# A change to a kernel

A Trainium2 kernel in Tile for eight cores. Each change is traced through the code before it is run; then its result is given, and at the end why.

## The reference

~~~python
import numpy as np
import jax
import jax.numpy as jnp
def _softmax(x, axis=-1):
    return jax.nn.softmax(x, axis=axis)
def _gelu(x):
    return jax.nn.gelu(x, approximate=True)
def _silu(x):
    return jax.nn.silu(x)
def _sigmoid(x):
    return jax.nn.sigmoid(x)
def _layernorm(x, axis=-1, eps=1e-05):
    m = jnp.mean(x, axis=axis, keepdims=True)
    v = jnp.var(x, axis=axis, keepdims=True)
    return (x - m) / jnp.sqrt(v + eps)
def _scatter_add(tgt, idx, src, axis=0):
    return tgt.at[idx].add(src)
def _segment_sum(src, seg, n):
    return jax.ops.segment_sum(src, seg, n)
kernel_name = 'mk_seq_preln_d1_jaxref_r2_728c2d'
def setup_float32(seed: int=0):
    np.random.seed(seed)
    _w = jnp.asarray
    def _L0_attn_setup():
        import jax, jax.numpy as jnp
        import numpy as np
        FP32_EPS = 1.1920929e-07
        def rms_norm(x):
            return x * jax.lax.rsqrt(jnp.mean(x * x, axis=-1, keepdims=True) + FP32_EPS)
        key = jax.random.key(0)
        k1, k2, k3, k4 = jax.random.split(key, 4)
        n_embd, n_qkv = (512, 512)
        B, T = (4, 4096)
        def casted_init(k, out_f, in_f):
            s = 3.0 ** 0.5 * in_f ** (-0.5)
            return jax.random.uniform(k, (out_f, in_f), jnp.float32, -s, s)
        return {'x': jax.random.normal(k1, (B, T, n_embd), jnp.float32), 'w_qkv': casted_init(k2, 3 * n_qkv, n_embd), 'w_swiglu': casted_init(k3, 2 * n_embd, n_qkv), 'w_out': casted_init(k4, n_embd, n_embd)}
    _L0_attn_in = _L0_attn_setup()
    def _L0_ffn_setup():
        import jax, jax.numpy as jnp
        import numpy as np
        E = 8
        K = 2
        B, S, H = (4, 1024, 512)
        key = jax.random.key(0)
        k1, k2, k3 = jax.random.split(key, 3)
        hidden_states = jax.random.normal(k1, (B, S, H), dtype=jnp.float32)
        weight = jax.random.normal(k2, (E, H, H), dtype=jnp.float32) * 0.02
        bias = jnp.zeros((E, H), dtype=jnp.float32)
        router_weight = jax.random.normal(k3, (E, H), dtype=jnp.float32) * 0.01
        router_bias = jnp.zeros((E,), dtype=jnp.float32)
        return {'hidden_states': hidden_states, 'weight': weight, 'bias': bias, 'router_weight': router_weight, 'router_bias': router_bias}
    _L0_ffn_in = _L0_ffn_setup()
    _d = {'L0_attn_x': _L0_attn_in['x'], 'L0_attn_w_qkv': _L0_attn_in['w_qkv'], 'L0_attn_w_swiglu': _L0_attn_in['w_swiglu'], 'L0_attn_w_out': _L0_attn_in['w_out'], 'L0_ffn_weight': _L0_ffn_in['weight'], 'L0_ffn_bias': _L0_ffn_in['bias'], 'L0_ffn_router_weight': _L0_ffn_in['router_weight'], 'L0_ffn_router_bias': _L0_ffn_in['router_bias']}
    _x0 = _d['L0_attn_x']
    _d['L0_attn_x'] = jax.random.normal(jax.random.fold_in(jax.random.key(0), 1), (8, 1024, 512), dtype=_x0.dtype)
    del _x0
    return _d
def reference_float32(L0_attn_x, L0_attn_w_qkv, L0_attn_w_swiglu, L0_attn_w_out, L0_ffn_weight, L0_ffn_bias, L0_ffn_router_weight, L0_ffn_router_bias):
    def _L0_attn_ref(x, w_qkv, w_swiglu, w_out):
        import jax, jax.numpy as jnp
        import numpy as np
        FP32_EPS = 1.1920929e-07
        def rms_norm(x):
            return x * jax.lax.rsqrt(jnp.mean(x * x, axis=-1, keepdims=True) + FP32_EPS)
        qkv = jnp.einsum('btd,ed->bte', rms_norm(x), w_qkv)
        q, k, v = jnp.split(qkv, 3, axis=-1)
        q = rms_norm(q)
        k = rms_norm(k)
        w = jnp.exp(k)
        kv = w * v
        w = jnp.cumsum(w, axis=1)
        kv = jnp.cumsum(kv, axis=1)
        y = kv / (w + 1e-06)
        y = jax.nn.sigmoid(q) * y
        uv = jnp.einsum('bte,fe->btf', y, w_swiglu)
        u, g = jnp.split(uv, 2, axis=-1)
        return x + jnp.einsum('btd,ed->bte', u * jax.nn.silu(g), w_out)
    def _L0_ffn_ref(hidden_states, weight, bias, router_weight, router_bias):
        import jax, jax.numpy as jnp
        import numpy as np
        E = 8
        K = 2
        B, S, H = (4, 1024, 512)
        b, s, h = hidden_states.shape
        flat = hidden_states.reshape(b * s, h)
        logits = flat @ router_weight.T + router_bias
        scores = jax.nn.softmax(logits, axis=-1)
        _, topk_idx = jax.lax.top_k(scores, K)
        y = jnp.einsum('th,ehk->tek', flat, weight) + bias[None]
        sel = jnp.take_along_axis(y, topk_idx[:, :, None], axis=1)
        out = sel.sum(axis=1).reshape(b, s, h)
        return out
    x = L0_attn_x
    x = x + _L0_attn_ref(_layernorm(x, axis=-1), L0_attn_w_qkv, L0_attn_w_swiglu, L0_attn_w_out)
    x = x + _L0_ffn_ref(_layernorm(x, axis=-1), L0_ffn_weight, L0_ffn_bias, L0_ffn_router_weight, L0_ffn_router_bias)
    return x
_drawn_inputs = setup_float32
def setup_float32(seed=0):
    import zlib
    import numpy as np
    out = dict(_drawn_inputs(seed))
    spreads = {'L0_ffn_bias': (0.0, 0.1), 'L0_ffn_router_bias': (0.0, 0.1)}
    factors = {'L0_attn_w_qkv': 2.906}
    for name, (base, spread) in spreads.items():
        noise = np.random.default_rng([zlib.crc32(name.encode()), seed]).standard_normal(out[name].shape)
        drawn = base * np.exp(spread * noise) if base else spread * noise
        out[name] = jnp.asarray(drawn.astype(out[name].dtype))
    for name, factor in factors.items():
        out[name] = (out[name] * factor).astype(out[name].dtype)
    return out
def setup_inputs():
    return {k: jnp.asarray(v).astype(jnp.bfloat16) for k, v in setup_float32(0).items()}
def reference(**inputs):
    out = reference_float32(**{k: v.astype(jnp.float32) for k, v in inputs.items()})
    return jax.tree.map(lambda v: v.astype(jnp.bfloat16), out)
~~~

## The kernel

This version passes the check below. Parts that the changes do not touch are left out, as marked.

~~~python
import numpy as np
import ml_dtypes
from concourse import bass, mybir
from contextlib import ExitStack
BF = mybir.dt.bfloat16
F32 = mybir.dt.float32
U32 = mybir.dt.uint32
ACT = mybir.ActivationFunctionType
ALU = mybir.AluOpType
ET = mybir.EngineType
D = 512
# ... lines 12 to 17 stand in the diff
LAT = 0.2
def input_shard_spec():
    return {"L0_attn_x": (("core_a", "core_b", "hbm"), None, None)}
class Plan:
    def __init__(self, caps):
        self.caps = caps
        self.ops = []
        self.last_w = {}
        self.readers = {}
        self.tag = {}
        self.users = {}
    def op(self, eng, dur, fn, r=(), w=(), alloc=(), prio=0.0, after=0.0):
        i = len(self.ops)
        deps = set()
        for key, tag in alloc:
            self.tag[key] = tag
        for k in r:
            deps.update(self.last_w.get(k, ()))
        for k in w:
            deps.update(self.last_w.get(k, ()))
            deps.update(self.readers.get(k, ()))
        for k in w:
            self.last_w[k] = [i]
            self.readers[k] = []
        for k in r:
            self.readers.setdefault(k, []).append(i)
        for k in set(r) | set(w):
            self.users[k] = self.users.get(k, 0) + 1
        deps.discard(i)
        self.ops.append(dict(eng=eng, dur=dur, fn=fn, deps=deps, keys=set(r) | set(w), alloc=[k for k, _ in alloc], prio=prio, after=after))
        return i
    def order(self):
        ops = self.ops
        n = len(ops)
        fin = [None] * n
        left = [len(o["deps"]) for o in ops]
        succ = [[] for _ in range(n)]
        for i, o in enumerate(ops):
            for d in o["deps"]:
                succ[d].append(i)
        free = {t: [0.0] * c for t, c in self.caps.items()}
        users = dict(self.users)
        lastuse = {}
        eng = {}
        ready = [i for i in range(n) if left[i] == 0]
        seq = []
        while ready:
            best = None
            for i in ready:
                o = ops[i]
                s = max(eng.get(o["eng"], 0.0), o["after"])
                for d in o["deps"]:
                    s = max(s, fin[d] + (LAT if ops[d]["eng"] != o["eng"] else 0.0))
                need = {}
                ok = True
                for k in o["alloc"]:
                    t = self.tag[k]
                    j = need.get(t, 0)
                    need[t] = j + 1
                    f = sorted(free[t])
                    if j >= len(f):
                        ok = False
                        break
                    s = max(s, f[j] + LAT)
                if not ok:
                    continue
# ... lines 84 to 90 stand in the diff
            e = s + o["dur"]
            fin[i] = e
            eng[o["eng"]] = e
            for k in o["alloc"]:
                f = free[self.tag[k]]
                f.remove(min(f))
            for k in o["keys"]:
                lastuse[k] = max(lastuse.get(k, 0.0), e)
                users[k] -= 1
                if users[k] == 0 and k in self.tag:
                    free[self.tag[k]].append(lastuse[k])
            seq.append((s, i))
            for j in succ[i]:
                left[j] -= 1
                if left[j] == 0:
                    ready.append(j)
        assert len(seq) == n
        return [i for _, i in sorted(seq, key=lambda z: z[0])]
def kernel(tc, ins, outs):
    nc = tc.nc
    x_d = ins["L0_attn_x"]
    wqkv_d = ins["L0_attn_w_qkv"]
    wsw_d = ins["L0_attn_w_swiglu"]
    wo_d = ins["L0_attn_w_out"]
    we_d = ins["L0_ffn_weight"]
    be_d = ins["L0_ffn_bias"]
    rw_d = ins["L0_ffn_router_weight"]
    rb_d = ins["L0_ffn_router_bias"]
    out = outs[0]
    p = np.arange(128)
    ident_np = np.eye(128, dtype=np.float32)
    tri_np = (p[:, None] <= p[None, :]).astype(np.float32)
    cst_np = np.concatenate([ident_np, tri_np, 1.0 - tri_np, np.ones((128, 128), np.float32)], axis=1).astype(ml_dtypes.bfloat16)
    sel_np = np.zeros((8, 8, 128), np.float32)
# ... lines 125 to 131 stand in the diff
        b = np.float32(np.asarray(e1).astype(ml_dtypes.bfloat16))
        rows.append(b)
        e1 = np.float32(e1 - b)
    eps_np = np.tile(np.array(rows, np.float32)[:, None], (1, 512)).astype(ml_dtypes.bfloat16)
    cst_d = nc.inline_tensor(cst_np)
# ... lines 137 to 144 stand in the diff
        sp = st.enter_context(tc.sbuf_pool(name="small", bufs=4))
# ... lines 146 to 174 stand in the diff
        xr = x_d[0].rearrange("(t p) d -> p t d", p=128)
        out_r = out[:, :, :].rearrange("r (t p) d -> t p r d", p=128)
# ... lines 177 to 197 stand in the diff
        def wt(key, shape, dt):
            tag = key[0]
            T[key] = wp.tile(shape, dt, name=tag, tag=tag, bufs=CAPS[tag])
            return T[key]
        def ps(key, shape, dt):
            tag = P.tag[key]
            T[key] = pp.tile(shape, dt, name=tag, tag=tag, bufs=CAPS[tag])
            return T[key]
        V, S, G, PE = nc.vector, nc.scalar, nc.gpsimd, nc.tensor
        def small(key, shape, dt=F32, bufs=4):
            T[key] = sp.tile(shape, dt, name=key[0], tag=key[0], bufs=bufs)
            return T[key]
        def cost(e, n, x=1.0):
            return {"A": 0.19 + n * 0.000833, "D": 0.075 + n * 0.00104 * x, "G": 0.12 + n * 0.0017 * x, "P": n * COL}[e]
        def transposes(key, src, rows=128):
            t = ps(key, [128, KC, rows], BF)
            idn = ident if rows == 128 else ident[0:rows, 0:rows]
            for k in range(KC):
                PE.transpose(t[:, k, :], src(k), idn)
        def wtrans(nm, src, rows, scale, eng, dst, sem, after, prio):
            key = ("trw", nm)
            idn = ident if rows == 128 else ident[0:rows, 0:rows]
            def tr():
# ... lines 221 to 236 stand in the diff
        def rsq_ops(o, i, tmp, eps, r, w, prio, n):
            P.op("D", 0.1, lambda: V.tensor_scalar(tmp(), i(), eps, None, ALU.add), r=r, w=[(w, "t")], prio=prio)
            P.op("G", 0.5 + 0.17 * n, lambda: G.tensor_tensor(o(), tmp(), mhalf[:, 0:n], ALU.pow), r=[(w, "t")], w=[w], prio=prio)
        def stats(t0, t1, after, prio):
            n = t1 - t0
            mv = cp.tile([128, n, 2], F32, name=f"mv{t0}")
            s = cp.tile([128, 7, n], F32, name=f"st{t0}")
            for t in range(t0, t1):
                def f(t=t):
                    bs = sp.tile([128, 6], F32, name="bs", tag="bs")
                    V.bn_stats(bs[:], x_sb[:, t, :])
                    V.bn_aggr(mv[:, t - t0, :], bs[:])
                P.op("D", 0.75, f, w=[("mv", t)], after=after, prio=prio)
            m, v = mv[:, :, 0], mv[:, :, 1]
            rstd, sc, nms, rp1, nmr, tmp, tmp2 = (s[:, i, :] for i in range(7))
            a, b = ("rstd", t0), ("rst2", t0)
            rsq_ops(lambda: rstd, lambda: v, lambda: tmp, LN_EPS, [("mv", t) for t in range(t0, t1)], a, prio, n)
            def f1():
                V.tensor_tensor(tmp2, rstd, rstd, ALU.mult)
                V.tensor_tensor(tmp2, tmp2, v, ALU.mult)
            P.op("D", 0.15, f1, r=[a], w=[("q", t0)], prio=prio)
            rsq_ops(lambda: tmp2, lambda: tmp2, lambda: tmp, RMS_EPS, [("q", t0)], b, prio, n)
            def f2():
                V.tensor_tensor(sc, tmp2, rstd, ALU.mult)
                V.scalar_tensor_tensor(nms, m, -1.0, sc, ALU.mult, ALU.mult)
                V.scalar_tensor_tensor(nmr, m, -1.0, rstd, ALU.mult, ALU.mult)
                V.tensor_scalar(rp1, rstd, 1.0, None, ALU.add)
            P.op("D", 0.3, f2, r=[a, b], w=[("stat", t) for t in range(t0, t1)], prio=prio)
            for t in range(t0, t1):
                C[t] = [z[:, t - t0:t - t0 + 1] for z in (sc, nms, rp1, nmr)]
        cc_box = []
# ... lines 268 to 277 stand in the diff
            def ld(j=j):
                if j == 0:
                    G.dma_start(out=x_sb[:, 4:8], in_=xr[:, 4:8])
                else:
# ... lines 282 to 291 stand in the diff
            def k(nm, *a):
                return (nm, t) + a
            def pr(o):
                return b0 + o
            P.op("G", 1.0, lambda: G.tensor_scalar(xall[:, t, :], x_sb[:, t, :], C[t][2], C[t][3], ALU.mult, ALU.add),
                 r=[("stat", t)], w=[k("x2")], prio=pr(5))
            P.op("D", 0.25, lambda: V.tensor_scalar(wt(k("xn"), [128, D], BF)[:], x_sb[:, t, :], C[t][0], C[t][1], ALU.mult, ALU.add),
                 r=[("stat", t)], w=[k("xn")], alloc=[(k("xn"), "xn")], prio=pr(-3))
            P.op("P", cost("P", 512), lambda: transposes(k("trx"), lambda c: T[k("xn")][:, c * 128:(c + 1) * 128]),
                 r=[k("xn")], w=[k("trx")], alloc=[(k("trx"), "tr")], prio=pr(-2))
            P.op("D", 0.35, lambda: V.tensor_copy(wt(k("xnT"), [128, KC, 128], BF)[:], T[k("trx")][:]),
                 r=[k("trx")], w=[k("xnT")], alloc=[(k("xnT"), "xnT")], prio=pr(-1.5))
            def proj(j):
                pq = ps(k("mm", j), [128, D], F32)
                for c in range(KC):
                    PE.matmul(pq[:].rearrange("p (r f) -> p r f", r=8), lhsT=T[k("xnT")][:, c, :], rhs=wqT[j][:, :, c, :], start=(c == 0), stop=(c == KC - 1))
            def square(j, col):
                junk = wp.tile([128, D], BF, name="junk", tag="junk", bufs=1)
                if j == 1:
                    small(k("ms"), [128, 2])
                S.activation(junk[:], T[k("mm", j)][:], ACT.Square, scale=float(D) ** -0.5, accum_out=T[k("ms")][:, col:col + 1])
            def rr():
                r_ = small(k("rr"), [128, 2])
                S.activation(r_[:], T[k("ms")][:], ACT.Ln, bias=bc[:, 0:1])
                S.activation(r_[:], r_[:], ACT.Exp, scale=-0.5)
            for i, j in enumerate((1, 0)):
                P.op("P", cost("P", 2048), lambda j=j: proj(j), r=[k("xnT")] + [("w", ("q", j))], w=[k("mm", j)],
                     alloc=[(k("mm", j), "mm")], prio=pr(i))
                P.op("A", cost("A", 512) + 0.1, lambda j=j: square(j, j), r=[k("mm", j)], w=[k("ms", j)], prio=pr(1 + i))
            P.op("A", 0.4, rr, r=[k("ms", 0), k("ms", 1)], w=[k("rr")], prio=pr(3))
            P.op("P", cost("P", 2048), lambda: proj(2), r=[k("xnT")] + [("w", ("q", 2))], w=[k("mm", 2)],
                 alloc=[(k("mm", 2), "mm")], prio=pr(2))
            P.op("A", cost("A", 512), lambda: S.activation(wt(k("w"), [128, D], BF)[:], T[k("mm", 1)][:], ACT.Exp, scale=T[k("rr")][:, 1:2]),
                 r=[k("rr"), k("mm", 1)], w=[k("w")], alloc=[(k("w"), "w")], prio=pr(3.5))
            P.op("A", cost("A", 512), lambda: S.activation(wt(k("eq"), [128, D], BF)[:], T[k("mm", 0)][:], ACT.Exp, scale=T[k("rr")][:, 0:1]),
                 r=[k("rr"), k("mm", 0)], w=[k("eq")], alloc=[(k("eq"), "eq")], prio=pr(4))
            P.op("D", cost("D", 512), lambda: V.tensor_tensor(wt(k("kv"), [128, D], BF)[:], T[k("w")][:], T[k("mm", 2)][:], ALU.mult),
                 r=[k("w"), k("mm", 2)], w=[k("kv")], alloc=[(k("kv"), "kv")], prio=pr(4))
            def csum(bank, m, src, first):
                if t == 0 and first:
                    if bank is cw:
                        PE.matmul(cw[:], lhsT=ones[0:3, :], rhs=epsr[:], start=True, stop=True, skip_group_check=True)
                    PE.matmul(bank[:], lhsT=m, rhs=src[:], start=(bank is ckv), stop=True, skip_group_check=True)
                else:
                    PE.matmul(bank[:], lhsT=m, rhs=src[:], start=False, stop=True, skip_group_check=True)
            P.op("P", cost("P", 512), lambda: csum(cw, tri, T[k("w")], True), r=[k("w")], w=["cw"], prio=pr(4.5))
            P.op("P", cost("P", 512), lambda: csum(ckv, tri, T[k("kv")], True), r=[k("kv")], w=["ckv"], prio=pr(5))
            P.op("D", cost("D", 512), lambda: V.scalar_tensor_tensor(wt(k("den"), [128, D], F32)[:], T[k("eq")][:], 1.0, cw[:], ALU.add, ALU.mult),
# ... lines 340 to 342 left out
            P.op("D", cost("D", 512), lambda: V.tensor_tensor(wt(k("y"), [128, D], BF)[:], ckv[:], T[k("den")][:], ALU.mult),
                 r=["ckv", k("den")], w=[k("y")], alloc=[(k("y"), "y")], prio=pr(7))
# ... lines 345 to 349 left out
            P.op("D", 0.35, lambda: V.tensor_copy(wt(k("yT"), [128, KC, 128], BF)[:], T[k("try")][:]),
                 r=[k("try")], w=[k("yT")], alloc=[(k("yT"), "yT")], prio=pr(8))
# ... lines 352 to 360 left out
            P.op("D", 0.35, lambda: V.tensor_scalar(T[k("eg")][:], T[k("eg")][:], 1e18, None, ALU.min), w=[k("eg")], prio=pr(10))
# ... lines 362 to 364 left out
            P.op("D", cost("D", 512), lambda: V.tensor_tensor(T[k("sg")][:], T[k("sg")][:], T[k("g")][:], ALU.mult), r=[k("g")], w=[k("sg")], prio=pr(11.5))
            P.op("D", cost("D", 512), lambda: V.tensor_tensor(wt(k("zT"), [128, KC, 128], BF)[:], T[k("sg")][:], T[k("u")][:], ALU.mult),
                 r=[k("u"), k("sg")], w=[k("zT")], alloc=[(k("zT"), "zT")], prio=pr(12))
            def attn():
                pa = ps(k("at"), [128, D], F32)
                for c in range(KC):
                    PE.matmul(pa[:].rearrange("p (r f) -> p r f", r=8), lhsT=T[k("zT")][:, c, :], rhs=woT[:, :, c, :], start=(c == 0), stop=(c == KC - 1))
            P.op("P", cost("P", 2048), attn, r=[k("zT")] + [("w", "o")], w=[k("at")], alloc=[(k("at"), "mm")], prio=pr(12.5))
            x2 = xall[:, t, :]
            def res2():
                V.tensor_tensor(x2, T[k("at")][:], x2, ALU.add)
            P.op("D", cost("D", 512), res2, r=[k("at")], w=[k("x2")], prio=pr(13))
            def bn():
                bs = sp.tile([128, 6], F32, name="bs", tag="bs")
                V.bn_stats(bs[:], x2)
                mv = small(k("mv2"), [128, 2])
                V.bn_aggr(mv[:], bs[:])
            P.op("D", 0.75, bn, r=[k("x2")], w=[k("mv2")], prio=pr(13.5))
            def rs_add():
                V.tensor_scalar(small(k("rt"), [128, 1])[:], T[k("mv2")][:, 1:2], LN_EPS, None, ALU.add)
            def rs_pow():
                G.tensor_tensor(small(k("rs"), [128, 1])[:], T[k("rt")][:], mhalf[:, 0:1], ALU.pow)
            P.op("D", 0.1, rs_add, r=[k("mv2")], w=[k("rt")], prio=pr(13.6))
            P.op("G", 0.7, rs_pow, r=[k("rt")], w=[k("rs")], prio=pr(13.8))
            P.op("D", 0.4, lambda: V.tensor_scalar(wt(k("h"), [128, D], F32)[:], x2, T[k("mv2")][:, 0:1], T[k("rs")][:], ALU.subtract, ALU.mult),
                 r=[k("x2"), k("rs")], w=[k("h")], alloc=[(k("h"), "h")], prio=pr(14))
            P.op("G", 0.6, lambda: G.tensor_copy(wt(k("hi"), [128, D], BF)[:], T[k("h")][:]), r=[k("h")], w=[k("hi")], alloc=[(k("hi"), "hi")], prio=pr(14.2))
            P.op("G", 0.85, lambda: G.tensor_tensor(wt(k("lo"), [128, D], BF)[:], T[k("h")][:], T[k("hi")][:], ALU.subtract),
                 r=[k("h"), k("hi")], w=[k("lo")], alloc=[(k("lo"), "lo")], prio=pr(14.4))
            for i, (nm, src) in enumerate((("hiT", "hi"), ("loT", "lo"))):
                P.op("P", cost("P", 512), lambda nm=nm, src=src: transposes(k("tr" + nm), lambda c: T[k(src)][:, c * 128:(c + 1) * 128]),
                     r=[k(src)], w=[k("tr" + nm)], alloc=[(k("tr" + nm), "tr")], prio=pr(14.6 + .4 * i))
                P.op("A", cost("A", 512), lambda nm=nm: S.copy(wt(k(nm), [128, KC, 128], BF)[:], T[k("tr" + nm)][:]),
                     r=[k("tr" + nm)], w=[k(nm)], alloc=[(k(nm), nm)], prio=pr(14.8 + .4 * i))
            def logits():
                pl = ps(k("pl"), [128, 8], F32)
                for nm, s0 in (("hiT", True), ("loT", False)):
                    for c in range(KC):
                        PE.matmul(pl[:], lhsT=T[k(nm)][:, c, :], rhs=rwT[:, c, :], start=(s0 and c == 0), stop=False)
                PE.matmul(pl[:], lhsT=ones[0:1, :], rhs=rb[:], start=False, stop=True)
            P.op("P", 0.5, logits, r=[k("hiT"), k("loT"), ("rw",)], w=[k("pl")], alloc=[(k("pl"), "tr")], prio=pr(15.5))
            def top():
                lg = small(k("lg"), [128, 8])
                V.tensor_copy(lg[:], T[k("pl")][:])
                mx = small(k("mx"), [128, 8])
                V.max(mx[:], lg[:])
                ix = small(k("ix"), [128, 8], U32)
# ... lines 412 to 427 stand in the diff
                    PE.matmul(pb[:, e, :], lhsT=sel[:, hf * 4 + e, :], rhs=T[k("mT")][:], start=True, stop=True)
            def mbc(hf):
# ... lines 430 to 439 stand in the diff
                    PE.matmul(po[:], lhsT=T[k("mT")][:], rhs=be[:], start=True, stop=False)
                po = T[k("po")]
                for c in range(KC):
                    PE.matmul(po[:], lhsT=T[k("hm", e)][:, c, :], rhs=we[:, e, c, :], start=False, stop=(e == NE - 1 and c == KC - 1))
            for e in range(NE):
                P.op("D", 0.35, lambda e=e: V.tensor_tensor(wt(k("hm", e), [128, KC, 128], BF)[:], T[k("hiT")][:], T[k("mb")][:, e:e + 1, :].broadcast_to([128, KC, 128]), ALU.mult),
                     r=[k("hiT"), k("mb")], w=[k("hm", e)], alloc=[(k("hm", e), "hm")], prio=pr(F + e * 2 - 2))
                P.op("P", cost("P", 2048 + (512 if e == 0 else 0)), lambda e=e: moe(e), r=[k("hm", e), k("mT")], w=[k("po")],
# ... lines 448 to 463 stand in the diff
~~~

## The check

Each version is built for the chip and then run in the instruction-level simulator with its race detector on. The run must end, and the outputs must be finite and agree with the reference within bounds. A version can fail by a data race, a semaphore race, a deadlock, NaN or inf, wrong values, a read of memory that it has not written, or a refusal by the build. The simulator fills memory that was never written with NaN and refuses most reads of bytes that still belong to an earlier tile. Tile gives a tile its slot at its first write; tiles of one tag take their slots in the order in which the code first writes them, while other ready work may be reordered; a deadlock over slots is found when the kernel is built.

## Change 1, to the kernel above

~~~diff
--- before.py
+++ after.py
@@ -12,6 +12,9 @@
 KC = 4
 NT = 8
 NE = 8
+NS = 6
+NJ = 2 * NS + 7
+CAP = NS * 128
 LN_EPS = 1e-5
 RMS_EPS = 1.1920929e-07
 COL = 0.000513
@@ -84,7 +87,7 @@
                 c = (max(s, eng.get(o["eng"], 0.0) + 0.12), o["prio"], i, s)
                 if best is None or c < best:
                     best = c
-            assert best is not None, "stuck"
+            assert best is not None, ("stuck", [(ops[i]["eng"], ops[i]["alloc"], sorted(ops[i]["keys"], key=str)[:4], ops[i]["prio"]) for i in ready][:20], {k: len(v) for k, v in free.items()})
             _, _, i, s = best
             o = ops[i]
             ready.remove(i)
@@ -125,7 +128,10 @@
     for e in range(8):
         sel_np[e, e, :] = 1.0
     sel_np = sel_np.reshape(8, 1024).astype(ml_dtypes.bfloat16)
-    iota_np = np.tile(np.arange(8, dtype=np.float32), (128, 1))
+    iota_np = np.zeros((128, 8 + 48 + NJ * 8), np.float32)
+    iota_np[:, 0:8] = np.arange(8)
+    iota_np[:, 8:8 + 8 * NS] = np.tile(np.arange(NS) * 128.0, 8)
+    iota_np[:, 56:] = np.repeat(np.arange(NJ), 8)
     e1 = np.float32(1e-6)
     rows = []
     for _ in range(3):
@@ -137,8 +143,8 @@
     sel_d = nc.inline_tensor(sel_np)
     eps_d = nc.inline_tensor(eps_np)
     iota_d = nc.inline_tensor(iota_np)
-    CAPS = dict(tr=2, mm=3, po=1, xn=1, xnT=2, junk=1, w=2, eq=2, kv=2, den=2, y=2, yT=2, eg=2, sg=2, zT=2, h=1, hi=2, lo=1,
-                hiT=3, loT=2, mb=2, hm=4, ot=2)
+    CAPS = dict(tr=2, mm=3, po=1, X=5, XT=2, Y=3, Y1=2, mk=2, xn=1, xnT=2, junk=1, w=2, eq=2, kv=2, den=1, y=2, yT=2, eg=1, sg=1, zT=2, h=1, hi=3, lo=1,
+                hiT=3, loT=2, mb=1, hm=3, ot=2)
     with ExitStack() as st:
         cp = st.enter_context(tc.sbuf_pool(name="const", bufs=1))
         wp = st.enter_context(tc.sbuf_pool(name="work", bufs=1))
@@ -146,29 +152,35 @@
         pp = st.enter_context(tc.psum_pool(name="ps", bufs=1))
         cst = cp.tile([128, 512], BF, name="cst")
         sel = cp.tile([8, 8, 128], BF, name="sel")
-        iota = cp.tile([128, 8], F32, name="iota")
+        iota_t = cp.tile([128, 56 + NJ * 8], F32, name="iota")
+        iota = iota_t[:, 0:8]
+        kst = iota_t[:, 8:8 + 8 * NS].rearrange("p (e k) -> p e k", e=8)
+        jst = iota_t[0:1, 56:].rearrange("p (j e) -> p j e", e=8)
         ident, tri, ctri, ones = (cst[:, i * 128:(i + 1) * 128] for i in range(4))
         x_sb = cp.tile([128, NT, D], BF, name="x_sb")
         xall = cp.tile([128, NT, D], F32, name="xall")
         epsr = cp.tile([3, D], BF, name="epsr")
         bc = cp.tile([128, 3], F32, name="bc")
+        cst32 = cp.tile([128, 8], F32, name="cst32")
         mhalf = cp.tile([128, 8], F32, name="mhalf")
         every = [cp.tile([128, 8, D], BF, name=f"ev{t}") for t in range(NT)]
         we = cp.tile([128, NE, KC, D], BF, name="we")
         be = cp.tile([8, D], BF, name="be")
-        rw_n = cp.tile([8, D], BF, name="rw_n")
+        rw_n = wp.tile([128, D], BF, name="rw_n", tag="Y1", bufs=CAPS["Y1"])
         rb = cp.tile([1, 8], BF, name="rb")
         wqT = [cp.tile([128, 8, KC, 64], BF, name=f"wqT{j}") for j in range(3)]
         wswT = cp.tile([128, 8, KC, 128], BF, name="wswT")
         woT = cp.tile([128, 8, KC, 64], BF, name="woT")
-        wq_n = cp.tile([64, 3, D], BF, name="wq_n")
-        wsw_n = cp.tile([128, D], BF, name="wsw_n")
-        wo_n = cp.tile([64, D], BF, name="wo_n")
+        dp = st.enter_context(tc.tile_pool(name="dr", bufs=1, space=bass.MemoryType.DRAM))
+        Xs = dp.tile([8 * CAP + 7 * 128, D], BF, name="Xs")
+        Ys = dp.tile([NJ * 128, D], BF, name="Ys")
+        keep = {}
+        for t in range(NS):
+            keep["m0", t] = cp.tile([128, 8], F32, name=f"m0_{t}")
+            keep["m1", t] = cp.tile([128, 8], F32, name=f"m1_{t}")
+            keep["r", t] = cp.tile([128, 2], F32, name=f"r_{t}")
+        nreg = cp.tile([1, 2 * NJ], mybir.dt.int32, name="nreg")
         mine = {}
-        for j in range(3):
-            mine["q", j] = cp.tile([128, KC, 64], BF, name=f"mq{j}")
-        mine["sw"] = cp.tile([128, KC, 128], BF, name="msw")
-        mine["o"] = cp.tile([128, KC, 64], BF, name="mo")
         rwT = cp.tile([128, KC, 8], BF, name="rwT")
         cw = pp.tile([128, D], F32, name="cw")
         ckv = pp.tile([128, D], F32, name="ckv")
@@ -177,21 +189,31 @@
         pid = nc.sync.partition_id()
         nc.scalar.preload_act_table_set("natural_log_exp_and_others")
         nc.sync.dma_start(out=cst[:], in_=cst_d[:, :])
-        nc.sync.dma_start(out=wq_n[:], in_=wqkv_d[:, :].rearrange("(j q) d -> q j d", j=3)[bass.ds(pid * 64, 64)])
-        nc.sync.dma_start(out=x_sb[:, 0:1], in_=xr[:, 0:1])
+        wq_s = wqkv_d[:, :].rearrange("(j q) d -> q j d", j=3)[bass.ds(pid * 64, 64)]
+        wq_n = []
+        for j in (1, 0, 2):
+            wq_n.append(wp.tile([128, D], BF, name=f"wq_n{j}", tag="X", bufs=CAPS["X"]))
+        wq_n = [wq_n[1], wq_n[0], wq_n[2]]
+        wsw_n = wp.tile([128, D], BF, name="wsw_n", tag="X", bufs=CAPS["X"])
+        wo_n = wp.tile([128, D], BF, name="wo_n", tag="X", bufs=CAPS["X"])
+        for j in (1, 0, 2):
+            nc.sync.dma_start(out=wq_n[j][0:64, :], in_=wq_s[:, j])
+            if j == 1:
+                nc.sync.dma_start(out=x_sb[:, 0:1], in_=xr[:, 0:1])
         nc.sync.dma_start(out=wsw_n[:], in_=wsw_d[bass.ds(pid * 128, 128), :])
-        nc.sync.dma_start(out=wo_n[:], in_=wo_d[bass.ds(pid * 64, 64), :])
+        nc.sync.dma_start(out=wo_n[0:64, :], in_=wo_d[bass.ds(pid * 64, 64), :])
         nc.sync.dma_start(out=x_sb[:, 1:2], in_=xr[:, 1:2])
         nc.sync.dma_start(out=x_sb[:, 2:4], in_=xr[:, 2:4])
         nc.sync.dma_start(out=epsr[:], in_=eps_d[:, :])
-        nc.sync.dma_start(out=rw_n[:], in_=rw_d[:, :])
-        nc.sync.dma_start(out=iota[:], in_=iota_d[:, :])
+        nc.sync.dma_start(out=rw_n[0:8, :], in_=rw_d[:, :])
+        nc.sync.dma_start(out=iota_t[:], in_=iota_d[:, :])
         nc.sync.dma_start(out=sel[:], in_=sel_d[:, :].rearrange("k (e p) -> k e p", e=8))
         nc.sync.dma_start(out=be[:], in_=be_d[:, :])
         nc.sync.dma_start(out=rb[:], in_=rb_d[:].rearrange("(o e) -> o e", o=1))
         for i, b in enumerate((RMS_EPS, 20.0 * 0.6931471805599453 * -1.0, 1.0)):
             nc.vector.memset(bc[:, i:i + 1], b)
         nc.vector.memset(mhalf[:], -0.5)
+        nc.vector.memset(cst32[:], 1.0)
         P = Plan(CAPS)
         T = {}
         C = {}
@@ -221,16 +243,19 @@
                 t = ps(key, [128, KC, rows], BF)
                 for k in range(KC):
                     PE.transpose(t[:, k, :], src(k), idn)
-            P.op("P", 0.5, tr, w=[key], alloc=[(key, "tr")], after=after, prio=prio)
+            mtag = "Y" if nm[0] == "q" else "XT"
+            P.op("L", 0.0, lambda: None, w=[("stg", nm)], alloc=[(("stg", nm), "X")], prio=-9)
+            P.op("P", 0.5, tr, r=[("stg", nm)], w=[key], alloc=[(key, "tr")], after=after, prio=prio)
             def evac():
+                mine[nm] = wp.tile([128, D], BF, name="mine", tag=mtag, bufs=CAPS[mtag])[:, 0:KC * rows].rearrange("p (c f) -> p c f", c=KC)
                 if eng == "D":
-                    V.tensor_scalar(mine[nm][:], T[key][:], scale, None, ALU.mult)
+                    V.tensor_scalar(mine[nm], T[key][:], scale, None, ALU.mult)
                 else:
-                    S.mul(mine[nm][:], T[key][:], scale)
-            P.op(eng, 0.4, evac, r=[key], w=[("mine", nm)], prio=prio)
+                    S.mul(mine[nm], T[key][:], scale)
+            P.op(eng, 0.4, evac, r=[key, ("stg", nm)], w=[("mine", nm)], alloc=[(("mine", nm), mtag)], prio=prio)
             def send():
                 cc = cc_box[0]
-                cc.remote_dma_broadcast_einops(dst[:], mine[nm][:], remote_sem=cc.sems[sem], repeat="R p c f -> S p R c f")
+                cc.remote_dma_broadcast_einops(dst[:], mine[nm], remote_sem=cc.sems[sem], repeat="R p c f -> S p R c f")
                 cc.wait_inc(cc.sems[sem], 16, acquire=[dst[:]])
             P.op("G", 0.4, send, r=[("mine", nm)], w=[("wsent", nm)], prio=prio)
             P.op("X" + str(nm), 3.5, lambda: None, r=[("wsent", nm)], w=[("w", nm)], prio=prio)
@@ -268,10 +293,10 @@
         shared = [w[:] for w in wqT] + [wswT[:], woT[:]] + [e[:] for e in every]
         cc_box.append(st.enter_context(tc.collective(replica_groups=[list(range(8))], shared_outs=shared, sems=5 + NT)))
         for i, j in enumerate((1, 0, 2)):
-            wtrans(("q", j), lambda k, j=j: wq_n[:, j, k * 128:(k + 1) * 128], 64, -1.0 if j == 0 else 1.0, "ADA"[i], wqT[j], j, 3.5, 0 + .1 * i)
+            wtrans(("q", j), lambda k, j=j: wq_n[j][0:64, k * 128:(k + 1) * 128], 64, -1.0 if j == 0 else 1.0, "ADA"[i], wqT[j], j, 3.5, 0 + .1 * i)
         stats(0, 1, 3.5, 1)
         wtrans("sw", lambda k: wsw_n[:, k * 128:(k + 1) * 128], 128, 1.0, "D", wswT, 3, 4.5, 2)
-        wtrans("o", lambda k: wo_n[:, k * 128:(k + 1) * 128], 64, 1.0, "A", woT, 4, 4.5, 2.5)
+        wtrans("o", lambda k: wo_n[0:64, k * 128:(k + 1) * 128], 64, 1.0, "A", woT, 4, 4.5, 2.5)
         stats(1, 2, 5.5, 5)
         stats(2, 4, 6.5, 10)
         for j in range(5):
@@ -282,10 +307,145 @@
                     G.dma_start(out=we[:, 2 * j - 2:2 * j], in_=we_d[2 * j - 2:2 * j].rearrange("e (k p) n -> p e k n", p=128))
             P.op("G", 0.5, ld, r=[("wsent", "o")], w=[("ld", j)], prio=3 + .1 * j)
         stats(4, 8, 18, 40)
-        P.op("P", 0.15, lambda: transposes(("trw", "rw"), lambda k: rw_n[:, k * 128:(k + 1) * 128], 8), w=[("trw", "rw")], alloc=[(("trw", "rw"), "tr")], after=15, prio=18)
+        P.op("P", 0.15, lambda: transposes(("trw", "rw"), lambda k: rw_n[0:8, k * 128:(k + 1) * 128], 8), w=[("trw", "rw")], alloc=[(("trw", "rw"), "tr")], after=15, prio=18)
         P.op("D", 0.15, lambda: V.tensor_copy(rwT[:], T["trw", "rw"][:]), r=[("trw", "rw")], w=[("rw",)], prio=18)
-        STEP = 16.0
-        FSTEP = 18.0
+        STEP = 10.0
+        msum = [cp.tile([128, 8], BF, name=f"msum{i}") for i in range(2)]
+        def sparse_ops(t, k, pr):
+            def rank():
+                rk = ps(k("rk"), [128, 8], F32)
+                PE.matmul(rk[:], lhsT=tri, rhs=T[k("mk")][:], start=True, stop=(t == 0))
+                if t > 0:
+                    PE.matmul(rk[:], lhsT=ones, rhs=msum[(t - 1) % 2][:], start=False, stop=True)
+            P.op("P", 0.15, rank, r=[k("mk"), ("msum", t - 1)], w=[k("rk")], alloc=[(k("rk"), "tr")], prio=pr(16.2))
+            def msum_up():
+                if t == 0:
+                    V.tensor_copy(msum[0][:], T[k("mk")][:])
+                else:
+                    V.tensor_tensor(msum[t % 2][:], msum[(t - 1) % 2][:], T[k("mk")][:], ALU.add)
+            P.op("D", 0.1, msum_up, r=[k("mk"), ("msum", t - 1)], w=[("msum", t)], prio=pr(16.2))
+            def slots():
+                r = keep["r", t]
+                si = small(k("si"), [128, 2], U32)
+                for i, m in enumerate(("m0", "m1")):
+                    jk = small(("jk", t, i), [128, 8])
+                    V.scalar_tensor_tensor(jk[:], T[k("rk")][:], -1.0, keep[m, t][:], ALU.add, ALU.mult, accum_out=r[:, i:i + 1])
+                V.scalar_tensor_tensor(si[:], T[k("ixf")][:], float(CAP), r[:], ALU.mult, ALU.add)
+            P.op("D", 0.5, slots, r=[k("rk")], w=[k("si")], prio=pr(16.3))
+            for i in range(2):
+                def scat(i=i):
+                    ins_ = G.indirect_dma_start(out=Xs[:, :], out_offset=bass.IndirectOffsetOnAxis(ap=T[k("si")][:, i:i + 1], axis=0),
+                                                in_=T[k("hi")][:], in_offset=None)
+                    for o in scats:
+                        tc.declare_no_dep(ins_.ins if hasattr(ins_, "ins") else ins_, o, reason="the rows of two scatters are disjoint")
+                    scats.append(ins_.ins if hasattr(ins_, "ins") else ins_)
+                P.op("G", 1.4, scat, r=[k("si"), k("hi")], w=[("scat", t, i)], prio=pr(16.5))
+        scats = []
+        def dispatch_ops():
+            pr0 = 110.0
+            if True:
+                def counts():
+                    t = ps(("cnt",), [128, 8], F32)
+                    PE.matmul(t[:], lhsT=ones, rhs=msum[(NS - 1) % 2][:], start=True, stop=True)
+                P.op("P", 0.1, counts, r=[("msum", NS - 1)], w=[("cnt",)], alloc=[(("cnt",), "tr")], prio=0)
+            T["nt"] = cp.tile([128, 8], F32, name="nt")
+            T["sx"] = cp.tile([128, 8], F32, name="sx")
+            T["si_"] = cp.tile([128, 8], F32, name="si_")
+            big = cp.tile([128, 8 * NS], F32, name="big")
+            cmp_ = cp.tile([1, NJ, 8], F32, name="cmp_")
+            cm2 = cp.tile([1, NJ, 8], F32, name="cm2")
+            ej = cp.tile([1, 4, NJ], F32, name="ej")
+            def calc():
+                b3 = big[:].rearrange("p (e k) -> p e k", e=8)
+                cnt = small(("cntS", 0), [128, 8])
+                V.tensor_copy(cnt[:], T["cnt",][:])
+                V.tensor_tensor(b3, cnt[:].unsqueeze(2).broadcast_to([128, 8, NS]), kst, ALU.is_gt)
+                V.tensor_reduce(T["nt"][:], b3, mybir.AxisListType.X, ALU.add)
+                V.tensor_tensor_scan(T["si_"][:], cst32[:], T["nt"][:], 0.0, ALU.mult, ALU.add)
+                V.tensor_tensor(T["sx"][:], T["si_"][:], T["nt"][:], ALU.subtract)
+                V.tensor_tensor(cmp_[:], T["si_"][0:1, :].unsqueeze(1).broadcast_to([1, NJ, 8]), jst, ALU.is_le)
+                V.tensor_tensor(cm2[:], cmp_[:], T["nt"][0:1, :].unsqueeze(1).broadcast_to([1, NJ, 8]), ALU.mult)
+                V.tensor_reduce(ej[:, 0, :], cmp_[:], mybir.AxisListType.X, ALU.add)
+                V.tensor_reduce(ej[:, 1, :], cm2[:], mybir.AxisListType.X, ALU.add)
+                V.tensor_tensor(ej[:, 2, :], jst[:, :, 0], ej[:, 1, :], ALU.subtract)
+                V.tensor_scalar(ej[:, 3, :], ej[:, 0, :], float(NS), None, ALU.mult)
+                V.tensor_tensor(ej[:, 2, :], ej[:, 2, :], ej[:, 3, :], ALU.add)
+                V.tensor_scalar(nreg[:, 0:NJ], ej[:, 2, :], 128.0, None, ALU.mult)
+                V.tensor_scalar(nreg[:, NJ:], ej[:, 0, :], 7.0, None, ALU.min)
+            P.op("D", 1.9, calc, r=[("cnt",)], w=[("nreg",)], prio=0)
+            for t in range(NS):
+                def gidx(t=t):
+                    gi = small(("gi", t), [128, 2], U32, bufs=NS)
+                    g = small(("gf", t), [128, 2])
+                    for i, m in enumerate(("m0", "m1")):
+                        jk = small(("jk", t, i + 2), [128, 8])
+                        V.scalar_tensor_tensor(jk[:], T["sx"][:], 128.0, keep[m, t][:], ALU.mult, ALU.mult, accum_out=g[:, i:i + 1])
+                    V.tensor_tensor(gi[:], g[:], keep["r", t][:], ALU.add)
+                P.op("D", 0.5, gidx, r=[("nreg",), ("si", t)], w=[("gi", t)], prio=120)
+            allsc = [("scat", t, i) for t in range(NS) for i in range(2)]
+            for j in range(NJ):
+                X, XT, Y = ("X", j), ("XT", j), ("Y", j)
+                def ldx(j=j):
+                    T["X", j] = wp.tile([128, D], BF, name="X", tag="X", bufs=CAPS["X"])
+                    row = nc.sync.value_load(nreg[0:1, j:j + 1], min_val=0, max_val=8 * CAP + 6 * 128)
+                    nc.sync.dma_start(out=T["X", j][:], in_=Xs[bass.ds(row, 128), :])
+                P.op("SP", 0.4, ldx, r=[("nreg",)] + allsc, w=[("Xi", j)], alloc=[(X, "X")], prio=pr0 + j)
+                P.op("Q", 0.5, lambda: None, r=[("Xi", j)], w=[("Xq", j)], prio=pr0 + j)
+                P.op("X", 0.0, lambda: None, r=[("Xq", j)], w=[X], prio=pr0 + j)
+                def trx(j=j):
+                    transposes(("trX", j), lambda c: T["X", j][:, c * 128:(c + 1) * 128])
+                P.op("P", cost("P", 512), trx, r=[X], w=[("trX", j)], alloc=[(("trX", j), "tr")], prio=pr0 + j)
+                e1, e2 = ("A", "D") if j % 2 else ("D", "A")
+                def ev1(j=j, e1=e1):
+                    o = T["XT", j] = wp.tile([128, KC, 128], BF, name="XT", tag="XT", bufs=CAPS["XT"])
+                    (V.tensor_copy if e1 == "D" else S.copy)(o[:], T["trX", j][:])
+                P.op(e1, cost(e1, 512) * (1 if e1 == "A" else .6), ev1, r=[("trX", j)], w=[XT], alloc=[(XT, "XT")], prio=pr0 + j)
+                def mmj(j=j):
+                    er = PE.value_load(nreg[0:1, NJ + j:NJ + j + 1], min_val=0, max_val=7)
+                    po = ps(("pj", j), [128, D], F32)
+                    for c in range(KC):
+                        PE.matmul(po[:], lhsT=T["XT", j][:, c, :], rhs=we[:, bass.ds(er, 1), c, :].rearrange("p o n -> p (o n)"), start=(c == 0), stop=(c == KC - 1))
+                P.op("P", cost("P", 2048) + 0.3, mmj, r=[XT, ("nreg",)], w=[("pj", j)], alloc=[(("pj", j), "mm")], prio=pr0 + j)
+                def ev2(j=j, e2=e2):
+                    o = T["Y", j] = wp.tile([128, D], BF, name="Y", tag="Y", bufs=CAPS["Y"])
+                    (V.tensor_copy if e2 == "D" else S.copy)(o[:], T["pj", j][:])
+                P.op(e2, cost(e2, 512), ev2, r=[("pj", j)], w=[Y], alloc=[(Y, "Y")], prio=pr0 + j)
+                P.op("SP", 0.1, lambda j=j: nc.sync.dma_start(out=Ys[j * 128:(j + 1) * 128, :], in_=T["Y", j][:]), r=[Y], w=[("Ys", j)], prio=pr0 + j)
+                P.op("Z%d" % j, 2.0, lambda: None, r=[("Ys", j)], w=[("Yd", j)], prio=pr0 + j)
+            for t in range(NS):
+                def k(nm, *a, t=t):
+                    return (nm, t) + a
+                pf = 140 + 3 * t
+                x2 = xall[:, t, :]
+                def bias(k=k):
+                    po = ps(k("pbi"), [128, D], F32)
+                    PE.matmul(po[:], lhsT=T[k("mT")][:], rhs=be[:], start=True, stop=True)
+                P.op("P", cost("P", 512), bias, r=[k("mT")], w=[k("pbi")], alloc=[(k("pbi"), "mm")], prio=pf - 40)
+                P.op("D", cost("D", 512), lambda k=k, x2=x2: V.tensor_tensor(x2, T[k("pbi")][:], x2, ALU.add), r=[k("pbi")], w=[k("x2")], prio=pf - 40)
+                for i in range(2):
+                    def gat(t=t, i=i, k=k):
+                        if i == 0:
+                            d = x_sb[:, t, :]
+                        else:
+                            d = wt(k("Y1"), [128, D], BF)[:]
+                        G.indirect_dma_start(out=d, out_offset=None, in_=Ys[:, :], in_offset=bass.IndirectOffsetOnAxis(ap=T["gi", t][:, i:i + 1], axis=0))
+                    P.op("G", 1.5, gat, r=[("gi", t)] + [("Yd", j) for j in range(NJ)], w=[k("gt", i)], alloc=[(k("Y1"), "Y1")] if i else (), prio=pf)
+                    P.op("W%d" % i, 2.0, lambda: None, r=[k("gt", i)], w=[k("gd", i)], prio=pf)
+                P.op("D", cost("D", 512), lambda t=t, x2=x2: V.tensor_tensor(x2, x2, x_sb[:, t, :], ALU.add), r=[k("gd", 0)], w=[k("x2")], prio=pf)
+                def fin(k=k, x2=x2):
+                    V.tensor_tensor(wt(k("ot"), [128, D], BF)[:], x2, T[k("Y1")][:], ALU.add)
+                P.op("D", cost("D", 512), fin, r=[k("gd", 1), k("x2"), k("Y1")], w=[k("ot")], alloc=[(k("ot"), "ot")], prio=pf)
+                send_ops(t, pf)
+        def send_ops(t, prio):
+            def send():
+                cc = cc_box[0]
+                ot = T["ot", t]
+                cc.remote_dma_broadcast_einops(every[t][:], ot[:], remote_sem=cc.sems[5 + t], repeat="R p f -> S p R f")
+                cc.wait_inc(cc.sems[5 + t], 16, acquire=[every[t][:]])
+            P.op("G", 0.4, send, r=[("ot", t)], w=[("sent", t)], prio=prio)
+            P.op("Q", 3.0, lambda: None, r=[("sent", t)], w=[("arr", t)], prio=prio)
+            P.op("SP", 0.1, lambda: nc.sync.dma_start(out=out_r[t], in_=every[t][:]), r=[("arr", t)], w=[("sto", t)], prio=prio)
+            P.op("Q", 3.2, lambda: None, r=[("sto", t)], w=[("sto2", t)], prio=prio)
         def tile_ops(t):
             b0 = 12.0 + t * STEP
             last = t == NT - 1
@@ -412,16 +572,22 @@
                 V.max_index(ix[:], mx[:], lg[:])
                 ixf = small(k("ixf"), [128, 2])
                 V.tensor_copy(ixf[:], ix[:, 0:2])
-                m0 = small(k("m0"), [128, 8])
-                V.tensor_scalar(m0[:], iota[:], ixf[:, 0:1], None, ALU.is_equal)
-                mk = small(k("mk"), [128, 8], BF)
-                V.scalar_tensor_tensor(mk[:], iota[:], ixf[:, 1:2], m0[:], ALU.is_equal, ALU.add)
-            P.op("D", 0.7, top, r=[k("pl")], w=[k("mk")], prio=pr(16))
+                m0 = keep["m0", t] if t < NS else small(k("m0"), [128, 8])
+                V.tensor_scalar(m0[:], iota, ixf[:, 0:1], None, ALU.is_equal)
+                mk = wp.tile([128, 8], BF, name="mk", tag="mk", bufs=2)
+                T[k("mk")] = mk
+                if t < NS:
+                    m1 = keep["m1", t]
+                    V.tensor_scalar(m1[:], iota, ixf[:, 1:2], None, ALU.is_equal)
+                    V.tensor_tensor(mk[:], m0[:], m1[:], ALU.add)
+                else:
+                    V.scalar_tensor_tensor(mk[:], iota, ixf[:, 1:2], m0[:], ALU.is_equal, ALU.add)
+            P.op("D", 0.7, top, r=[k("pl")], w=[k("mk")], alloc=[(k("mk"), "mk")], prio=pr(16))
             def maskT():
                 pm = ps(k("pm"), [8, 128], BF)
                 PE.transpose(pm[:], T[k("mk")][:], ident)
             P.op("P", 0.1, maskT, r=[k("mk")], w=[k("pm")], alloc=[(k("pm"), "tr")], prio=pr(16.2))
-            P.op("D", 0.15, lambda: V.tensor_copy(small(k("mT"), [8, 128], BF)[:], T[k("pm")][:]), r=[k("pm")], w=[k("mT")], prio=pr(16.4))
+            P.op("D", 0.15, lambda: V.tensor_copy(small(k("mT"), [8, 128], BF, bufs=NS + 1)[:], T[k("pm")][:]), r=[k("pm")], w=[k("mT")], prio=pr(16.4))
             def pbc(hf):
                 pb = ps(k("pb", hf), [128, 4, 128], F32)
                 for e in range(4):
@@ -430,10 +596,13 @@
                 if hf == 0:
                     wt(k("mb"), [128, 8, 128], BF)
                 S.copy(T[k("mb")][:, hf * 4:hf * 4 + 4, :], T[k("pb", hf)][:])
+            if t < NS:
+                sparse_ops(t, k, pr)
+                return
             for hf in range(2):
                 P.op("P", cost("P", 512), lambda hf=hf: pbc(hf), r=[k("mT")], w=[k("pb", hf)], alloc=[(k("pb", hf), "mm")], prio=pr(16.6 + hf * .2))
                 P.op("A", cost("A", 512), lambda hf=hf: mbc(hf), r=[k("pb", hf)], w=[k("mb")], alloc=[(k("mb"), "mb")] if hf == 0 else (), prio=pr(16.8 + hf * .2))
-            F = 19.0 + t * (FSTEP - STEP)
+            F = 100.0
             def moe(e):
                 if e == 0:
                     po = ps(k("po"), [128, D], F32)
@@ -448,16 +617,12 @@
                      alloc=[(k("po"), "po")] if e == 0 else (), prio=pr(F + e * 2), after=30.0)
             P.op("D", cost("D", 512), lambda: V.tensor_tensor(wt(k("ot"), [128, D], BF)[:], T[k("po")][:], x2, ALU.add),
                  r=[k("po"), k("x2")], w=[k("ot")], alloc=[(k("ot"), "ot")], prio=pr(F + 17))
-            def send():
-                cc = cc_box[0]
-                ot = T[k("ot")]
-                cc.remote_dma_broadcast_einops(every[t][:], ot[:], remote_sem=cc.sems[5 + t], repeat="R p f -> S p R f")
-                cc.wait_inc(cc.sems[5 + t], 16, acquire=[every[t][:]])
-                nc.sync.dma_start(out=out_r[t], in_=every[t][:])
-            P.op("G", 0.4, send, r=[k("ot")], w=[k("sent")], prio=pr(F + 18))
+            send_ops(t, pr(F + 18))
         for t in range(NT):
             tile_ops(t)
+            if t == NS - 1:
+                dispatch_ops()
         order = P.order()
-        st.enter_context(tc.manual_schedule(engines={ET.PE, ET.Activation, ET.DVE, ET.Pool}))
+        st.enter_context(tc.manual_schedule(engines={ET.PE, ET.Activation, ET.DVE, ET.Pool, ET.SP}))
         for i in order:
             P.ops[i]["fn"]()
~~~

### Trace

1. Hunks in order.
   - Constants: `NS = 6`, `NJ = 19`, `CAP = 768`. The stuck assert gains text. `iota_np` widens to 8+48+152 = 208 columns.
   - `CAPS`: new tags X=5, XT=2, Y=3, Y1=2, mk=2; den, eg, sg, mb drop to 1, hm to 3; hi rises to 3.
   - Tiles: weight staging moves to tags X and Y1. DRAM tiles `Xs` (7040 rows) and `Ys` (2432 rows) appear, with `keep`, `nreg`, `cst32`.
   - Loads are split per j; `wtrans` takes `mine` from Y or XT.
   - `sparse_ops`, `dispatch_ops`, `send_ops` are new. Tiles 0..5 go sparse; 6 and 7 keep the dense path. SP joins the manual schedule.

2. Staging names. Tiles are created for j = 1, 0, 2, then `[wq_n[1], wq_n[0], wq_n[2]]` gives index 0 to j=0 and index 1 to j=1. First writes come in the order 1, 0, 2, then wsw and wo: five writes, five X slots. The plan reserves the same five with `("stg", nm)` and frees them at `evac`, which needs the transposes of that tile. For `wq_n` and `wo_n` the rows read are `[0:64]`, exactly those loaded. `rw_n[0:8, :]` is written and read over eight rows. `mine` uses Y three times and XT twice, within the caps. This part is consistent.

3. PSUM. Tags tr 2, mm 3, po 1, plus `cw` and `ckv`, make 8 banks of one 2 KiB bank each. `rk` and `cnt` take tr; `pj` and `pbi` take mm, 512 fp32 = one bank. `rank` starts with `start=True` and adds the second matmul with `start=False`, as an accumulation chain requires. No ninth bank arises.

4. Space. Large constants: 8192+16384+65536+32768+12288+8192+4096 = 147456 bytes per partition. cst, sel, iota, epsr and be add 5952; the little constants about 3200, giving 156608. Work tags excluding eg and sg: 49216. Small tiles with 32-byte padding: about 3904. The sum is 209728, against about 208 KiB. How many bytes eg and sg add rests on lines left out, so the total cannot be closed; the tightness is a risk, not a finding.

5. Rank arithmetic. `tri` is p <= q, so `rk` is the inclusive count in this tile plus all earlier masks from `msum`. `(rk - 1) * m0` summed gives a zero-based rank within the expert. For a token of expert 3 with rank 40, `si` = 3·768+40 = 2344. At most 768 tokens meet one expert, so regions never overlap. The two picks of a token have different experts. Every index is unique, which justifies the declared absence of dependency among scatters.

6. `msum` alternates two buffers. For t=2, `msum_up` rewrites `msum[0]`, which `rank` of t=1 reads. The plan has no edge between them, yet `mk` of t=2 comes about a STEP after `mk` of t=1, while `rank` of t=1 is a short operation ready at once. The emitted order keeps the read first, and Tile then adds the wait. `counts` reads `msum[1]`, written at t=5 and never rewritten.

7. Dispatch numbers. `nt` counts thresholds 0, 128, ..., 640 below the count, hence ceil(count/128). `si_` is the running total, `sx` the exclusive one. For j, `cmp_` counts experts whose end is <= j, so `ej0` is the expert and row = (j - tiles before + 6·expert)·128. Totals run from 12 to 19. A j past the total gives expert 8, row = 6144 + (j - total)·128, at most 6144+768; with 128 rows it ends at 7040, the size of `Xs`. Expert is clamped to 7. Bounds hold. Gather rows `sx*128 + r` lie below NJ·128, and every `Ys` block j is stored.

8. Deadlock on `mT`: seven slots, eight tiles, and `mT(7)` needs a slot that an earlier tile has freed, most likely that of `mT(0)`, whose last reader is `bias(0)`. Could `bias(0)` be emitted later? Its priority is 100 against 82+16.4 = 98.4 for `mT(7)`. The planner picks by earliest start before priority, and `bias(0)` has been ready since tile 0, needing only PE time and an mm slot. Across seven STEPs it should find a gap, though the plan does not model that tag. Unlikely, not excluded.

9. SP and dynamic loads. `nreg` is written by `calc` before `value_load` on SP and PE, both through an op that depends on `("nreg",)`. X slots turn over after the transposes of the tile five earlier, which the plan models. The Trainium skill's page on DMA says two DMAs through one engine are unordered, so `ldx` needs the scatters' completion; the accesses to tile `Xs` are tracked, and only scatter pairs are exempted.

10. Who writes `Xs` before `ldx`? The only writers are the scatters `out=Xs[:, :]`: 6·128·2 = 1536 rows of 7040. No memset or zero DMA on `Xs` is in the diff. `ldx` reads `Xs[bass.ds(row, 128), :]` in full. An expert with, say, 190 tokens fills 62 rows of its second tile, so 66 rows are unwritten. All eight counts would have to be multiples of 128 to avoid this.

11. Even in that case, total would be 12 and blocks j = 12..18 read rows 6144 upward, which no scatter can reach (largest `si` is 7·768+767 = 6143). If total were 19, some expert tiles must be partial. So on any routing, never-written rows are read.

12. Does a later line contain them? Row r of X becomes column r of `XT`, then row r of `pj`. If the transpose moves data unchanged, a NaN row stays its own row; `Ys` then holds NaN rows that no `gi` names, so the final output could remain finite. If the transpose is evaluated as the product with identity that the Trainium skill's TensorE page describes, NaN times zero spreads to every token of a partial tile and reaches the output. Either way `mmj`, both evacuations and `Ys` carry NaN on the way. No select or mask stands between.

13. Remaining places. `send_ops` uses `T["ot", t]`, the key `wt` set. `x_sb[:, t, :]` is overwritten by the gather after its early readers, under tile tracking. The DVE operands start at partition 0. `PE.value_load` feeds only the moving operand's offset.

14. Weighing. Reading unwritten `Xs` is certain on every schedule. Since such memory is filled with NaN, and only bytes of an earlier tile are refused, the expected symptom is NaN in the expert matmuls rather than a refused read. SBUF space and the `mT` slot are lesser possibilities. A pass remains conceivable only if NaN in ungathered rows is tolerated. Forecast: NaN met on the way through X, `pj` and `Ys`.

Verdict before the run: it produces NaN or inf (chance of passing: 24 in 100).

### Result

The version produced NaN or inf.

~~~text
concourse.bass_interp.WorkerFailure: Worker process crashed during simulation: 1 (exit code 1), 2 (exit code 1), 3 (exit code 1), 4 (exit code 1), 5 (exit code 1), 6 (exit code 1), 7 (exit code 1), 8 (exit code 1)
Worker 1 raised bass_rust.NonfiniteError: Xs_138 has 8192 nan elements, 12.5%
(The other workers' errors are in this exception's `raised`, and on stderr.)
~~~

## Trying a fix

Steps 10 and 11 already found this fault. `Xs_138 has 8192 nan elements, 12.5%` is 16 rows of 512 in one 128-row `ldx` read that no scatter filled. The read itself is refused, before `mmj`. Every row of `Xs` needs a finite value before the first scatter.

~~~diff
--- before.py
+++ after.py
@@ -215,4 +215,7 @@
         nc.vector.memset(mhalf[:], -0.5)
         nc.vector.memset(cst32[:], 1.0)
+        zx = wp.tile([128, D], BF, name="zx", tag="hm", bufs=CAPS["hm"])
+        nc.vector.memset(zx[:], 0.0)
+        nc.sync.dma_start(out=Xs[:, :].rearrange("(n p) d -> p n d", p=128), in_=zx[:].unsqueeze(1).broadcast_to([128, 8 * NS + 7, D]))
         P = Plan(CAPS)
         T = {}
~~~

The DMA writes 55·128 = 7040 rows of zeros, all of `Xs`, so no block read by `ldx` can meet NaN, and the first scatter should wait for it. The zero tile borrows an `hm` slot, idle until tile 6, so SBUF does not grow. Risks are the repeated source pattern, the scatter exemptions dropping an inherited wait on the zeroing, and later faults in the gathers that the crash hid. Chance of passing: 66 in 100.

The patched version passed the check.

The run confirms that with all 7040 rows of `Xs` zeroed, the build and the simulator pass, the repeated source pattern and the scatter exemptions included; the patched version was not run on a chip. The patch cures the fault that the check reports: each row that `ldx` reads has been written. The zeros that remain stand only in padding rows, whose results no gather reads. It gives up an `hm` slot until the DMA has read it, and the scatters follow one more store. A zero `nc.inline_tensor` as the DMA's source would need no such slot, but it was not tried.

## Why change 1 failed

What decides the case is the check's own rule that memory never written is NaN. Before the change no line of the diff's old side read a DRAM scratch buffer: `Xs` came with the change, and the dense `moe` path that tiles 0 to 5 lost took every token from tiles that had been written.

On a chip a padding row is one column of `lhsT`, gives only its own row of `pj` and `Ys`, and no gather reads that row, so it stays harmless as long as the transpose keeps stale NaN bits in their own row.

The trace in hindsight. The forecast was right on the outcome. Step 10 decided it, and step 11 rightly shows that no routing escapes.

Step 14 is false in "the expected symptom is NaN in the expert matmuls rather than a refused read": the message names `Xs`, the source of the `ldx` copy, before any expert matmul could take those rows. The "carry NaN on the way" of step 12 was therefore never reached, and its account of the transpose was not tested by any run.

Step 4 rested on left-out lines for `eg` and `sg`, and step 8 left `mT` open. The patched version keeps the same caps and adds its zero tile to a slot of `hm`, so both doubts are settled for build and simulator.

To carry over. When a dense path becomes a scatter into padded blocks that are read back whole, count the rows written against the rows read, idle blocks included, and look for an earlier write that fills the padding.
